# A change to a kernel

A Trainium2 kernel in raw Bass for eight cores. Each change is traced through the code before it is run; then its result is given, and at the end why.

## The inputs

From the reference program:

~~~python
kernel_name = 'mk_decoder_preln_d2_seqx_r8_25a1ff'
~~~

The reference program's inputs, by name, type and shape, before any split over the cores:

~~~text
x: float32 [16, 256, 128]
ctx_1024: float32 [16, 64, 128]
itok_BxSx64_0_2047: int32 [16, 256, 64]
mask_Bx1xSxS2_fk1: float32 [16, 1, 256, 64]
L0_attn_Wkv: float32 [128, 2048]
L0_attn_bkv: float32 [2048]
L0_attn_Wq: float32 [128, 1024]
L0_attn_bq: float32 [1024]
L0_attn_Wp: float32 [1024, 128]
L0_attn_bp: float32 [128]
L0_xattn_W_q: float32 [128, 128]
L0_xattn_W_kv_down: float32 [128, 128]
L0_xattn_W_kv_up: float32 [256, 128]
L0_xattn_W_out: float32 [128, 128]
L0_ffn_ln_scale: float32 [128]
L0_ffn_ln_bias: float32 [128]
L0_ffn_gate_w: float32 [8, 128]
L0_ffn_Wg: float32 [8, 128, 256]
L0_ffn_Wu: float32 [8, 128, 256]
L0_ffn_Wd: float32 [8, 256, 128]
L0_ffn_sWg: float32 [128, 256]
L0_ffn_sWu: float32 [128, 256]
L0_ffn_sWd: float32 [256, 128]
L1_attn_f_in_w: float32 [644, 128]
L1_attn_f_conv_w: float32 [384, 4]
L1_attn_f_conv_b: float32 [384]
L1_attn_f_dt_bias: float32 [4]
L1_attn_f_A_log: float32 [4]
L1_attn_f_Dp: float32 [4]
L1_attn_f_norm_w: float32 [256]
L1_attn_f_out_w: float32 [128, 256]
L1_attn_b_in_w: float32 [644, 128]
L1_attn_b_conv_w: float32 [384, 4]
L1_attn_b_conv_b: float32 [384]
L1_attn_b_dt_bias: float32 [4]
L1_attn_b_A_log: float32 [4]
L1_attn_b_Dp: float32 [4]
L1_attn_b_norm_w: float32 [256]
L1_attn_b_out_w: float32 [128, 256]
L1_xattn_W_q: float32 [128, 1024]
L1_xattn_W_k: float32 [128, 1024]
L1_xattn_W_v: float32 [128, 1024]
L1_xattn_W_o: float32 [1024, 128]
L1_ffn_gate_w: float32 [128, 8]
L1_ffn_gate_b: float32 [8]
L1_ffn_expert_w: float32 [8, 128, 128]
L1_ffn_expert_b: float32 [8, 128]
~~~

## The kernel

This version passes the check below. Parts that the changes do not touch are left out, as marked.

~~~python
from contextlib import ExitStack
import concourse.bass as bass
from concourse import mybir
F32 = mybir.dt.float32
F32R = mybir.dt.float32r
I32 = mybir.dt.int32
BF16 = mybir.dt.bfloat16
ALU = mybir.AluOpType
ACT = mybir.ActivationFunctionType
AX = mybir.AxisListType.X
LN_EXP = "natural_log_exp_and_others"
NCORES = 8
P = 128
BALL, S, D = 16, 256, 128
B = BALL // NCORES
U = S // P
NT = B * U
TOK = NT * P
K = 64
# ... lines 20 to 23 left out
    def sb(self, name, shape, dt=F32):
        return self.stack.enter_context(self.nc.sbuf_tensor(f"{self.prefix}_{name}", shape, dt))
    def ps(self, name, shape, dt=F32):
        return self.stack.enter_context(self.nc.psum_tensor(f"{self.prefix}_{name}", shape, dt))
    def sem(self, name):
        self.sems.append(self.nc.alloc_semaphore(f"{self.prefix}_{name}"))
        return self.sems[-1]
def bcast(ap, n, where):
    return ap.unsqueeze(where).to_broadcast(list(ap.shape[:where]) + [n] + list(ap.shape[where:]))
def product(pe, out, lhsT, rhs):
    for n, (a, b) in enumerate(((0, 1), (1, 0), (0, 0))):
        mm = pe.matmul(out, lhsT(a), rhs(b), start=(n == 0), stop=(n == 2))
# ... lines 36 to 40 left out
class Norm:
# ... lines 42 to 52 left out
    def count(self, dve, x, t):
        dve.bn_stats(self.stats[:, t, :], x).then_inc(self.sems.counted, 1)
# ... lines 55 to 60 left out
    def invert(self, act):
# ... lines 62 to 64 left out
        act.activation(self.rstd[:, :], self.ln[:, :], ACT.Exp, scale=-0.5).then_inc(self.sems.inverted, 1)
# ... lines 66 to 69 left out
class Weights:
# ... lines 71 to 76 left out
    def start(self, sp, group):
        for name in self.groups[group]:
            every = tuple(slice(None) for _ in self.dram[name].shape)
# ... lines 80 to 82 left out
def row_counter(m, w, bias):
    NEVER = -1e30
    PACK, BITS = 3, 7
    GROUPS = -(-K // PACK)
# ... lines 87 to 97 left out
    count = m.sb("count", [P, NT, GROUPS, PACK])
    log = wrap[:, :].rearrange("p (t k) -> p t k", k=K)
    step, counted, logged = m.sem("index_step"), m.sem("rows_counted"), m.sem("logged")
    named = count[:, :, :, :].rearrange("p t g r -> p t (g r)")[:, :, 0:K]
    def count_rows(dve):
# ... lines 103 to 133 left out
    def unpack(dve):
# ... lines 135 to 143 left out
        dve.tensor_copy(count[:, :, :, :].rearrange("p t g r -> p r g t"), digits[:, :, :, :]).then_inc(step, 1)
        dve.wait_ge(step, base + 5)
        dve.tensor_scalar(log, named, 1.0, None, ALU.max).then_inc(counted, 1)
        dve.tensor_scalar(bias[:, :, :], named, 0.0, NEVER, ALU.is_equal, ALU.mult).then_inc(counted, 1)
    def take_logs(act):
        act.wait_ge(counted, 1)
        act.activation(log, log, ACT.Ln).then_inc(logged, 1)
    def finish_bias(dve):
        dve.wait_ge(logged, 1)
        dve.wait_ge(counted, 2)
        dve.tensor_tensor(bias[:, :, :], bias[:, :, :], log, ALU.add).then_inc(counted, 1)
        dve.wait_ge(counted, 3)
    return count_rows, unpack, take_logs, finish_bias
def self_attention(nc, block, stack, x, ident, w, sems, own_norm, all_norm, next_norm, bias):
    H, HD = 16, 64
    HP = H // 2
    Q = B * H
    PP = P // BALL
    NALL = S // PP
    NCH = len(all_norm)
    CT = NALL // NCH
    HT = NALL // U
    NTURN = NALL // 4
    NSTEP = HT // 2
    SCALE = 1.0 / HD**0.5
    m = Scope(nc, stack, "sa", sems)
    with ExitStack() as until_queries:
        early = Scope(nc, until_queries, "sa", sems)
# ... lines 172 to 178 stand in the diff
    mh = m.sb("m_heads", [D, 4, 4, D])
# ... lines 180 to 193 stand in the diff
    own_ready, own_turned, own_high, own_low = (m.sem(n) for n in ("own_ready", "own_turned", "own_high", "own_low"))
    a_mm, a_high, a_low, qbias_mm, qbias_ready = (m.sem(n) for n in ("a_mm", "a_high", "a_low", "qbias_mm", "qbias_ready"))
    crow_mm, crow_ready, q_mm, q_ready, m_mm, m_ready = (m.sem(n) for n in ("crow_mm", "crow_ready", "q_mm", "q_ready", "m_mm", "m_ready"))
    xn_ready, xn_pool, xn_turned, xallT_ready, zeroed = (m.sem(n) for n in ("xn_ready", "xn_pool", "xn_turned", "xallT_ready", "zeroed"))
    scored, soft, exp_ready, probsT_ready = (m.sem(n) for n in ("scored", "soft", "exp_ready", "probsT_ready"))
# ... lines 199 to 207 stand in the diff
            tile = xall[:, CT * n + g, :]
            all_norm[n].tile(eng, tile, tile, g).then_inc(ready, 1)
    count_rows, unpack_counts, take_logs, finish_bias = row_counter(m, w, bias)
    @block.sync
    def _(sp):
        w.start(sp, "own")
        w.start(sp, "sa_bq")
        sp.dma_start(wqT[:, :, :], w.dram["sa_wqT"]).then_inc(qk_loaded, 16)
        sp.dma_start(wkT[:, :, :], w.dram["sa_wkT"]).then_inc(qk_loaded, 16)
        for n in range(NCH):
            sp.dma_start(xall[:, CT * n : CT * n + CT, :], w.dram["x_all"][:, CT * n : CT * n + CT, :]).then_inc(all_loaded[n], 16)
        for name in w.groups:
            if name not in ("own", "sa_bq"):
                w.start(sp, name)
    @block.gpsimd
    def _(pool):
        pool.memset(one[:, :], 1.0).then_inc(zeroed, 1)
        pool.memset(spread[:, :, :, :, :], 0.0).then_inc(zeroed, 1)
# ... lines 226 to 234 stand in the diff
        pe.wait_ge(own_ready, NT)
        for t in range(NT):
            mm = pe.transpose(ps_s[1][:, P * t : P * t + P], xn[:, t, :], ident[:, :])
        mm.then_inc(own_turned, 1)
        w.wait(pe, "sa_bq")
        bq = w["sa_bq"]
        pe.wait_ge(qk_loaded, 32)
        for n, h in enumerate(heads):
            r, c = HD * (h % 2), h // 2
            bank, at = place(h)
            mm = pe.matmul(ps_o[:, bank, P * at : P * at + P], wqT[r : r + HD, c, :], wkT[r : r + HD, c, :], start=True, stop=True)
            if n % 4 == 3:
                mm.then_inc(a_mm, 1)
        for c in range(HP):
            mm = pe.matmul(ps_x[0][:, 2 * c : 2 * c + 2], wkT[:, c, :], bq[:, c, :], start=True, stop=True)
        mm.then_inc(qbias_mm, 1)
        def turn(j):
            n, last = 4 * j // CT, (4 * j + 3) % CT
            pe.wait_ge(xn_ready, OWN_TILES * n + min(OWN_TILES, last + 1))
            if last >= OWN_TILES:
                pe.wait_ge(xn_pool, (CT - OWN_TILES) * n + last + 1 - OWN_TILES)
            if j >= 2:
                pe.wait_ge(xallT_ready, j - 1)
            else:
                pe.wait_ge(qbias_ready, 1)
            for g in range(4):
                mm = pe.transpose(ps_x[j % 2][:, P * g : P * g + P], xall[:, 4 * j + g, :], ident[:, :])
            mm.then_inc(xn_turned, 1)
        def queries(n):
            bank, at = place(heads[n])
            pe.wait_ge(a_low, bank + 1)
            if n >= 2:
                pe.wait_ge(q_ready, n - 1)
            product(pe, ps_s[n % 2][:, :], lambda half: ah[:, half, bank, at, :], lambda half: xnT[:, half, :]).then_inc(q_mm, 1)
        pe.wait_ge(own_low, 1)
# ... lines 270 to 325 stand in the diff
        own_norm.invert(act)
        act.wait_ge(own_turned, 1)
        act.activation(xnT[:, 0, :], ps_s[1][:, :], ACT.Copy).then_inc(own_high, 1)
        for n in range(4):
            act.wait_ge(a_mm, n + 1)
            act.activation(ah[:, 0, n, :, :], ps_o[:, n, :].rearrange("p (c d) -> p c d", d=D), ACT.Copy).then_inc(a_high, 1)
        act.wait_ge(qbias_mm, 1)
        act.activation(qbias[:, :], ps_x[0][:, 0:H], ACT.Copy).then_inc(qbias_ready, 1)
        act.wait_ge(qbias_ready, 1)
        all_norm[0].invert(act)
# ... lines 336 to 365 stand in the diff
        w.wait(dve, "own")
        for t in range(NT):
            own_norm.count(dve, x[:, t, :], t)
        own_norm.finish(dve)
        own_norm.ready(dve)
        for t in range(NT):
            own_norm.tile(dve, xn[:, t, :], x[:, t, :], t).then_inc(own_ready, 1)
        def statistics(n):
            dve.wait_ge(all_loaded[n], 16)
            for g in range(CT):
                all_norm[n].count(dve, xall[:, CT * n + g, :], g)
            all_norm[n].finish(dve)
        def apply(n):
            all_norm[n].ready(dve)
            normalise(dve, n, range(OWN_TILES), xn_ready)
        def split_a(n):
            dve.wait_ge(a_high, n + 1)
            dve.tensor_tensor(ah[:, 1, n, :, :], ps_o[:, n, :].rearrange("p (c d) -> p c d", d=D), ah[:, 0, n, :, :],
                              ALU.subtract).then_inc(a_low, 1)
        dve.wait_ge(own_high, 1)
        dve.tensor_tensor(xnT[:, 1, :], ps_s[1][:, :], xnT[:, 0, :], ALU.subtract).then_inc(own_low, 1)
        statistics(0)
        split_a(0)
        apply(0)
        statistics(1)
        split_a(1)
        split_a(2)
        apply(1)
        statistics(2)
        split_a(3)
        apply(2)
# ... lines 397 to 403 stand in the diff
                dve.wait_ge(soft, 6 * u)
            dve.tensor_reduce(rowmax[:, :], logits, AX, ALU.max).then_inc(soft, 1)
            dve.wait_ge(soft, 6 * u + 1)
            dve.tensor_tensor(shifted[:, :, :], logits, bcast(rowmax[:, :], BALL, 2), ALU.subtract).then_inc(soft, 1)
            dve.wait_ge(exp_ready, u + 1)
            dve.tensor_reduce(rowsum[:, :], probs[:, :, :], AX, ALU.add).then_inc(soft, 1)
            dve.wait_ge(soft, 6 * u + 3)
            dve.reciprocal(rinv[:, :], rowsum[:, :]).then_inc(soft, 1)
            dve.wait_ge(soft, 6 * u + 4)
            dve.wait_ge(zeroed, 2)
            if u:
                dve.wait_ge(probsT_ready, u)
            for e in range(2):
                pick = lambda ap: ap.rearrange("p (i e) t -> p i e t", e=2)[:, :, e, :]
# ... lines 418 to 437 stand in the diff
        _, self.experts, f = w.dram["ge_wg"].shape
        self.halves = [keep.sb(f"{n}_halves", [D, 2, self.experts, f], F32R) for n in ("wg", "wu")]
        self.w = w
        self.lnb_rows = keep.sb("ln_bias_rows", [D, P])
        self.gateS = keep.sb("gate_scaled", [D, 8])
        self.gbias = keep.sb("gate_bias", [P, 8])
        self.parts = [(n, slice(e, e + 3)) for e in range(0, self.experts, 3) for n in range(2)]
    def begin(self, m):
        self.high, self.low = m.sem("w_high"), m.sem("w_low")
        self.gate_prep, self.gbias_mm, self.gbias_ready = m.sem("gate_prep"), m.sem("gbias_mm"), m.sem("gbias_ready")
    def scale_gate(self, dve):
        self.w.wait(dve, "ge")
        dve.tensor_copy(self.lnb_rows[:, :], bcast(self.w["ge_bias"][:, 0], P, 1)).then_inc(self.gate_prep, 1)
        dve.tensor_scalar(self.gateS[:, :], self.w["ge_gateT"][:, :], self.w["ge_scale"][:, 0:1], None, ALU.mult).then_inc(self.gate_prep, 1)
    def gate_bias(self, pe, bank):
        pe.wait_ge(self.gate_prep, 2)
        pe.matmul(bank[:, 0:8], self.lnb_rows[:, :], self.w["ge_gateT"][:, :], start=True, stop=True).then_inc(self.gbias_mm, 1)
    def copy_gate_bias(self, dve, bank):
        dve.wait_ge(self.gbias_mm, 1)
        dve.tensor_copy(self.gbias[:, :], bank[:, 0:8]).then_inc(self.gbias_ready, 1)
    def copy_high(self, act, i):
        n, some = self.parts[i]
        act.activation(self.halves[n][:, 0, some, :], self.raw[n][:, some, :], ACT.Copy).then_inc(self.high, 1)
    def subtract(self, pool, i):
        n, some = self.parts[i]
        pool.wait_ge(self.high, i + 1)
        pool.tensor_tensor(self.halves[n][:, 1, some, :], self.raw[n][:, some, :], self.halves[n][:, 0, some, :], ALU.subtract).then_inc(self.low, 1)
class CrossContext:
    H, HD = 16, 64
    HP = H // 2
    SCALE = 1.0 / HD**0.5
    def __init__(self, keep, w):
        self.w = w
        self.keyed = keep.sb("keyed", [D, B, self.H, K])
        self.valued = keep.sb("valued", [P, B, self.HP, D])
        self.mask = keep.sb("mask_scaled", [P, NT, K])
    def begin(self, m):
        self.blocks = {n: m.sb(f"{n}_blocks", [P, B, self.HP, 2, K]) for n in ("key", "value")}
        self.banks = [m.ps(f"ps_w{n}", [P, 512]) for n in range(2)]
        self.zeroed, self.project_mm, self.block_ready = m.sem("zeroed"), m.sem("kv_mm"), m.sem("kv_ready")
        self.masked = m.sem("masked")
        self.fold_mm, self.folded = m.sem("fold_mm"), m.sem("folded")
    def zero(self, pool):
        for blocks in self.blocks.values():
            pool.memset(blocks[:, :, :, :, :], 0.0).then_inc(self.zeroed, 1)
# ... lines 483 to 485 left out
    def project(self, pe, which):
        if which == "value":
            pe.wait_ge(self.block_ready, 4)
        else:
            self.w.wait(pe, "xa")
        weight = self.w["xa_wk" if which == "key" else "xa_wv"]
        for c in range(self.HP):
            mm = pe.matmul(self.banks[c // 4][:, P * (c % 4) : P * (c % 4) + P], weight[:, P * c : P * c + P], self.w["ctxT"][:, :],
                           start=True, stop=True)
            if c % 4 == 3:
                mm.then_inc(self.project_mm, 1)
    def copy_blocks(self, act, which, half):
        act.wait_ge(self.zeroed, 2)
        act.wait_ge(self.project_mm, (2 if which == "value" else 0) + half + 1)
        for e in range(2):
            rows = slice(K * e, K * e + K)
            src = self.banks[half][rows, :].rearrange("p (c b k) -> p c b k", c=4, b=B)
            act.activation(self.blocks[which][rows, :, 4 * half : 4 * half + 4, e, :].rearrange("p b c k -> p c b k"), src,
                           ACT.Copy).then_inc(self.block_ready, 1)
    def fold(self, pe, j):
# ... lines 506 to 508 left out
        bank = self.banks[j % 2]
        if j < 4:
            for i in range(2):
                c = 2 * j + i
                mm = pe.matmul(bank[:, 256 * i : 256 * i + 256], self.w["xa_wqT"][:, c, :], self.blocks["key"][:, :, c, :, :], start=True, stop=True)
        else:
            b, half = (j - 4) // 2, (j - 4) % 2
            for i in range(4):
                c = 4 * half + i
                mm = pe.matmul(bank[:, D * i : D * i + D], self.blocks["value"][:, b, c, :, :].rearrange("p e k -> p (e k)"), self.w["xa_wo"][:, c, :],
                               start=True, stop=True)
        mm.then_inc(self.fold_mm, 1)
    def copy_folded(self, act, j):
        act.wait_ge(self.fold_mm, j + 1)
        bank = self.banks[j % 2]
        if j < 4:
            op = act.activation(self.keyed[:, :, 4 * j : 4 * j + 4, :].rearrange("p b (c e) k -> p c b (e k)", c=2),
                                bank[:, :].rearrange("p (c b k) -> p c b k", c=2, b=B), ACT.Copy, scale=self.SCALE)
        else:
            b, half = (j - 4) // 2, (j - 4) % 2
            op = act.activation(self.valued[:, b, 4 * half : 4 * half + 4, :], bank[:, :].rearrange("p (c d) -> p c d", d=D), ACT.Copy)
        op.then_inc(self.folded, 1)
def gathered_attention(nc, block, stack, x, ident, w, sems, norm, next_norm, bias, halves, cross):
    H, HD = 16, 8
    HP, VW = H // 2, 2 * (HD + 1)
    SCALE = 1.0 / HD**0.5
    HK = H * K
# ... lines 536 to 538 left out
    keys = m.sb("keys", [P, B, H, K])
    vals = m.sb("vals", [P, B, HP, VW])
    xn = m.sb("xn", [P, B, U, D])
    xnT = m.sb("xnT", [P, B, U * P])
    qT = m.sb("qT", [P, B, U * P])
    logits = m.sb("logits", [P, 2, H, K])
    rowmax = m.sb("rowmax", [P, 2, H])
    shifted = m.sb("shifted", [P, 2, H, K])
    probs = m.sb("probs", [P, 2, HK])
    probsT = m.sb("probsT", [P, 2, HP, P])
    rinv = m.sb("rinv", [P, 2, HP, 2])
    o = m.sb("o", [P, U, D])
    oT = m.sb("oT", [P, U, P])
    ps_s = m.ps("ps_s", [P, H, K])
    ps_p = m.ps("ps_p", [P, HP, P])
    ps_m = m.ps("ps_m", [P, 512])
    ps_o = m.ps("ps_o", [P, 512])
    halves.begin(m)
    cross.begin(m)
    ps_v = ps_s[:, 8:12, :].rearrange("p (b e) k -> p b (e k)", b=B)
    ps_q = [ps_m[:, 0 : U * P], ps_o[:, 0 : U * P]]
    ctx_mm, ctx_ready, key_mm, key_ready = (m.sem(n) for n in ("ctx_mm", "ctx_ready", "key_mm", "key_ready"))
    val_mm, val_ready, keys_ready, ones_ready = (m.sem(n) for n in ("val_mm", "val_ready", "keys_ready", "ones_ready"))
    xn_ready, xn_turned, xnT_ready, q_mm, qT_ready = (m.sem(n) for n in ("xn_ready", "xn_turned", "xnT_ready", "q_mm", "qT_ready"))
    scored, logits_ready, max_ready, shifted_ready = (m.sem(n) for n in ("scored", "logits_ready", "max_ready", "shifted_ready"))
    exp_ready, probs_turned, probsT_ready = (m.sem(n) for n in ("exp_ready", "probs_turned", "probsT_ready"))
    attended, rinv_ready, o_ready = m.sem("attended"), m.sem("rinv_ready"), m.sem("o_ready")
    o_turned, oT_ready, projected, x_out = (m.sem(n) for n in ("o_turned", "oT_ready", "projected", "x_out"))
    hmask, pmask = w["ga_hmask"], w["ga_pmask"]
    @block.gpsimd
    def _(pool):
        w.wait(pool, "ga")
        w.wait(pool, "ge")
        for h2 in range(2):
            col = vals[:, :, :, h2 * (HD + 1) + HD].rearrange("p b c -> p (b c)")
            pool.tensor_copy(col, bcast(pmask[:, h2], B * HP, 1)).then_inc(ones_ready, 1)
        cross.zero(pool)
        pool.wait_ge(key_ready, 1)
        for b in range(B):
            pool.tensor_tensor(keys[:, b, :, :], bcast(kT[:, b, :], H, 1), bcast(hmask[:, :], K, 2), ALU.mult).then_inc(keys_ready, 1)
# ... lines 579 to 582 left out
    def _(pe):
        w.wait(pe, "ga")
        pe.matmul(ps_m[:, 0 : B * K], w["ga_downT"][:, :], w["ctxT"][:, :], start=True, stop=True).then_inc(ctx_mm, 1)
        cross.project(pe, "key")
        pe.wait_ge(ctx_ready, 2)
        pe.matmul(ps_s[:, 0:B, :], w["ga_upT"][:, 0:D], cT[:, :, 0, :], start=True, stop=True).then_inc(key_mm, 1)
# ... lines 589 to 591 left out
        halves.gate_bias(pe, ps_o)
        def turn_x(b):
# ... lines 594 to 596 left out
            for u in range(U):
                mm = pe.transpose(ps_p[:, 4 * b + u, :], xn[:, b, u, :], ident[:, :])
            mm.then_inc(xn_turned, 1)
        def queries(b):
# ... lines 601 to 603 left out
            pe.matmul(ps_q[b], w["ga_qT"][:, :], xnT[:, b, :], start=True, stop=True).then_inc(q_mm, 1)
        def scores(n):
            b, u = n // U, n % U
            if n:
                pe.wait_ge(logits_ready, n)
            else:
                pe.wait_ge(val_ready, 1)
                pe.wait_ge(ones_ready, 2)
            if u == 0:
                pe.wait_ge(qT_ready, b + 1)
                pe.wait_ge(keys_ready, b + 1)
            for half in range(2):
                mm = pe.matmul(ps_s[:, 8 * half : 8 * half + 8, :], qT[:, b, P * u : P * u + P], keys[:, b, 8 * half : 8 * half + 8, :],
                               start=True, stop=True)
            mm.then_inc(scored, 1)
        def turn_probs(n):
            pe.wait_ge(exp_ready, n + 1)
            if n:
                pe.wait_ge(probsT_ready, 2 * n)
            for c in range(HP):
                mm = pe.transpose(ps_p[:, c, :], probs[:, n % 2, P * c : P * c + P], ident[:, :])
                if c % 4 == 3:
                    mm.then_inc(probs_turned, 1)
        def attend(n):
            if n:
                pe.wait_ge(o_ready, n)
            pe.wait_ge(probsT_ready, 2 * n + 2)
            for c in range(HP):
                mm = pe.matmul(ps_o[:, VW * c : VW * c + VW], probsT[:, n % 2, c, :], vals[:, n // U, c, :], start=True, stop=True)
            mm.then_inc(attended, 1)
        def turn_o(b):
            pe.wait_ge(o_ready, U * b + U)
            if b:
                pe.wait_ge(x_out, b)
# ... lines 638 to 640 left out
        def project(b):
            pe.wait_ge(oT_ready, b + 1)
            for u in range(U):
                mm = pe.matmul(ps_m[:, 256 + P * u : 256 + P * u + P], oT[:, u, :], w["ga_outT"][:, :], start=True, stop=True)
            mm.then_inc(projected, 1)
        for b in range(B):
            turn_x(b)
            queries(b)
        scores(0)
        cross.project(pe, "value")
# ... lines 651 to 674 left out
    def _(act):
        act.wait_ge(ctx_mm, 1)
        for e in range(2):
            act.activation(cT[:, :, e, :], ps_m[:, 0 : B * K].rearrange("p (b k) -> p b k", b=B), ACT.Copy).then_inc(ctx_ready, 1)
        act.wait_ge(key_mm, 1)
        act.activation(kT[:, :, :], ps_s[:, 0:B, :], ACT.Copy).then_inc(key_ready, 1)
# ... lines 681 to 683 left out
        for b in range(B):
            act.wait_ge(xn_turned, b + 1)
            act.activation(xnT[:, b, :].rearrange("p (u q) -> p u q", u=U), ps_p[:, 4 * b : 4 * b + U, :], ACT.Copy).then_inc(xnT_ready, 1)
            act.wait_ge(q_mm, b + 1)
            act.activation(qT[:, b, :], ps_q[b], ACT.Copy, scale=SCALE).then_inc(qT_ready, 1)
        for half in range(2):
            cross.copy_blocks(act, "key", half)
        halves.copy_high(act, 1)
        for half in range(2):
            cross.copy_blocks(act, "value", half)
        def exp(n):
# ... lines 695 to 697 left out
            act.activation(probs[:, n % 2, :], shifted[:, n % 2, :, :].rearrange("p h k -> p (h k)"), ACT.Exp).then_inc(exp_ready, 1)
        def copy_probs(n):
            if n >= 2:
                act.wait_ge(attended, n - 1)
            for half in range(2):
                act.wait_ge(probs_turned, 2 * n + half + 1)
                act.activation(probsT[:, n % 2, 4 * half : 4 * half + 4, :], ps_p[:, 4 * half : 4 * half + 4, :], ACT.Copy).then_inc(probsT_ready, 1)
        def copy_o(b):
            act.wait_ge(o_turned, b + 1)
            act.activation(oT[:, :, :], ps_m[:, 0:256].rearrange("p (u q) -> p u q", u=U), ACT.Copy).then_inc(oT_ready, 1)
# ... lines 708 to 730 left out
    def _(dve):
# ... lines 732 to 735 left out
        for b in range(B):
            for u in range(U):
                norm.tile(dve, xn[:, b, u, :], x[:, B * u + b, :], B * u + b).then_inc(xn_ready, 1)
# ... lines 739 to 741 left out
        src = ps_v.rearrange("p b (c e d) -> p (b c) e d", e=2, d=HD)
        dve.tensor_tensor(dst, src, bcast(bcast(pmask[:, :], HD, 2), B * HP, 1), ALU.mult).then_inc(val_ready, 1)
        def shift(n):
            b, u = n // U, n % U
            dve.wait_ge(scored, n + 1)
            if n >= 2:
                dve.wait_ge(shifted_ready, n - 1)
                dve.wait_ge(exp_ready, n - 1)
            dve.tensor_tensor(logits[:, n % 2, :, :], ps_s[:, :, :], bcast(bias[:, B * u + b, :], H, 1), ALU.add).then_inc(logits_ready, 1)
# ... lines 751 to 755 left out
        def divide(n):
            u = n % U
            dve.wait_ge(attended, n + 1)
# ... lines 759 to 761 left out
            dve.reciprocal(rinv[:, n % 2, :, :], out[:, :, :, HD]).then_inc(rinv_ready, 1)
            dve.wait_ge(rinv_ready, n + 1)
            dve.tensor_tensor(o[:, u, :].rearrange("p (c e d) -> p c e d", c=HP, e=2), out[:, :, :, 0:HD],
                              bcast(rinv[:, n % 2, :, :], HD, 3), ALU.mult).then_inc(o_ready, 1)
        def add(b):
            dve.wait_ge(projected, b + 1)
            view = x[:, :, :].rearrange("p (u b) d -> p u b d", u=U)[:, :, b, :]
            dve.tensor_tensor(view, view, ps_m[:, 256:512].rearrange("p (u d) -> p u d", u=U), ALU.add).then_inc(x_out, 1)
            dve.wait_ge(x_out, b + 1)
            for u in range(U):
                next_norm.count(dve, x[:, B * u + b, :], B * u + b)
# ... lines 773 to 782 left out
def gated_experts(nc, block, stack, x, ident, w, sems, norm, next_norm, halves):
# ... lines 784 to 787 left out
    order = w["ge_order"]
# ... lines 789 to 791 left out
    xn = m.sb("xn", [P, NT, D])
# ... lines 793 to 802 left out
    xn_ready, xn_turned = m.sem("xn_ready"), m.sem("xn_turned")
# ... lines 804 to 807 left out
    def _(pe):
# ... lines 809 to 811 left out
        mm.then_inc(xn_turned, 1)
# ... lines 813 to 817 left out
        def up(e, c):
# ... lines 819 to 821 left out
            for raw, bank in zip((wgs, wus), ps_u[c]):
                product(pe, bank[:, :], lambda half: raw[:, half, e, P * c : P * c + P], lambda half: xT[:, half, :]).then_inc(up_mm, 1)
# ... lines 824 to 839 left out
    def _(act):
# ... lines 841 to 844 left out
        act.activation(gs[:, 3, :], gs[:, 2, :], ACT.Exp, scale=-0.5).then_inc(gate_root, 1)
        act.wait_ge(xn_turned, 1)
        act.activation(xnT[:, :], ps_u[0][0][:, :], ACT.Copy).then_inc(xnT_ready, 1)
        act.activation(xT[:, 0, :], ps_u[0][0][:, :], ACT.Copy).then_inc(xT_high, 1)
        act.wait_ge(gated, 6)
        act.activation(gt[:, 3, :, :], gt[:, 2, :, :], ACT.Exp).then_inc(gate_exp, 1)
# ... lines 851 to 858 left out
    def _(dve):
# ... lines 860 to 862 left out
        for t in range(NT):
            norm.tile(dve, xn[:, t, :], x[:, t, :], t).then_inc(xn_ready, 1)
# ... lines 865 to 924 left out
        def add(e):
            dve.wait_ge(down_mm, e + 1)
            if e:
                dve.wait_ge(added, e)
            if e == 0:
                dve.tensor_tensor(x[:, :, :], x[:, :, :], ps_y[0][:, :, :], ALU.add).then_inc(added, 1)
            else:
                for t in range(NT):
                    op = dve.scalar_tensor_tensor(x[:, t, :], ps_y[e % 3][:, t, :], weight[:, t, e - 1 : e], x[:, t, :], ALU.mult, ALU.add)
                op.then_inc(added, 1)
# ... lines 935 to 947 left out
INNER, STATE, TAPS, HEADS = 256, 64, 4, 4
HEADDIM = INNER // HEADS
CONV = INNER + 2 * STATE
def state_space(nc, block, stack, x, ident, w, sems, norm, next_norm):
# ... lines 952 to 957 left out
    xn = m.sb("xn", [P, NT, D])
# ... lines 959 to 965 left out
    sc = m.sb("scores", [P, DIRS, NT, P])
# ... lines 967 to 988 left out
    padded, xn_ready, xn_turned, xnT_ready = (m.sem(n) for n in ("padded", "xn_ready", "xn_turned", "xnT_ready"))
# ... lines 990 to 1002 left out
    ps_d, ps_y, ps_e, ps_s, ps_t = banks[0:2], banks[2:4], banks[4], banks[5], banks[6:8]
# ... lines 1004 to 1039 left out
    def _(pe):
# ... lines 1041 to 1044 left out
        mm.then_inc(xn_turned, 1)
        pe.wait_ge(xnT_ready, 1)
        def project(d):
            win = w[f"{dirs[d]}_in"]
            for c in range(CH):
                if d:
                    pe.wait_ge(in_ready, CH * (d - 1) + c + 1)
                    pe.wait_ge(own_tap, CH * (d - 1) + c + 1)
                pe.matmul(ps_in[c][:, :], win[:, INNER + P * c : INNER + P * c + P], xnT[:, :], start=True, stop=True).then_inc(in_mm, 1)
            for g in range(NT):
                if d and g % 2 == 0:
                    pe.wait_ge(z_ready, 2 * (d - 1) + g // 2 + 1)
                mm = pe.matmul(ps_z[g // 2][:, INNER * (g % 2) : INNER * (g % 2) + INNER], xnT[:, P * g : P * g + P], win[:, 0:INNER], start=True, stop=True)
                if g % 2:
                    mm.then_inc(z_mm, 1)
# ... lines 1060 to 1108 left out
        def carry(v, q):
            d, g = tile(v, q)
            if q == 0:
# ... lines 1112 to 1114 left out
                pe.matmul(ps_s[0:STATE, 0:INNER], xb[:, d, g, INNER:], ud[:, :, :], start=True, stop=True).then_inc(state_mm, 1)
            else:
                pe.wait_ge(state_ready, v + 1)
                pe.matmul(ps_s[:, INNER : 2 * INNER], cs[0:STATE, d, P * g : P * g + P], st[:, :], start=True, stop=True).then_inc(inter_mm, 1)
        def turn(v, q):
            n = 2 * v + q
            pe.wait_ge(y3_ready, n + 1)
            if v:
                pe.wait_ge(out_ready, n - 1)
            for c in range(2):
                mm = pe.transpose(ps_t[q][:, P * c : P * c + P], y3[:, q, P * c : P * c + P], ident[:, :])
            mm.then_inc(turned, 1)
# ... lines 1127 to 1172 left out
    def _(act):
        norm.invert(act)
        act.wait_ge(xn_turned, 1)
        act.activation(xnT[:, :], banks[7][:, :], ACT.Copy).then_inc(xnT_ready, 1)
        w.wait(act, "ss")
        act.activation(aneg[:, :, :], w["ss_a_log"][:, :, :], ACT.Exp).then_inc(a_sem, 1)
        act.wait_ge(prep, 4)
        act.activation(small[:, 3, :, :, :], small[:, 2, :, :, :], ACT.Exp, scale=-1.0).then_inc(a_sem, 1)
        act.wait_ge(a_sem, 2)
        act.activation(small[:, 4, :, :, :], small[:, 3, :, :, :], ACT.Ln, bias=1.0).then_inc(a_sem, 1)
        act.preload_act_table(ACT.Silu)
        act.wait_ge(padded, DIRS)
        def copy_projections(d):
            for c in range(CH):
                act.wait_ge(in_mm, CH * d + c + 1)
                act.activation(pad[:, d, c, :, first(d) : first(d) + S], ps_in[c][:, :].rearrange("p (b s) -> p b s", b=B), ACT.Copy).then_inc(in_ready, 1)
                act.activation(acc[:, d, c, :, :], ps_in[c][:, :].rearrange("p (b s) -> p b s", b=B), ACT.Identity,
                               scale=conv_w(d)[:, c, TAPS - 1 : TAPS], bias=conv_b(d)[:, c : c + 1]).then_inc(own_tap, 1)
# ... lines 1191 to 1196 left out
        def copy_c(d):
            act.wait_ge(c_mm, d + 1)
            act.activation(cs[:, d, :], ps_c[:, :], ACT.Copy).then_inc(c_ready, 1)
        def copy_turned(d, g):
            act.wait_ge(turned_in, NT * d + g + 1)
            act.activation(xb[:, d, g, :], ps_turned[d][g % 2][:, 0 : INNER + STATE], ACT.Copy).then_inc(xb_ready, 1)
# ... lines 1203 to 1215 left out
        def decays(v, q):
# ... lines 1217 to 1220 left out
            act.activation(ex[:, q, :, :], ps_d[q][:, :].rearrange("p (h i) -> p h i", h=HEADS), ACT.Exp).then_inc(ex_ready, 1)
            if v:
                act.wait_ge(ud_ready if q == 0 else inter_ready, v)
            act.activation(eb[:, q, :], ps_e[:, 0:HEADS], ACT.Exp).then_inc(edge_ready, 1)
        def copy_state(v):
# ... lines 1226 to 1228 left out
            act.activation(st[:, :], ps_s[0:STATE, 0:INNER], ACT.Copy).then_inc(state_ready, 1)
        def square(v, q):
# ... lines 1231 to 1237 left out
            act.activation(yT[:, q, :, :], ps_t[q][:, 0:INNER].rearrange("p (c j) -> p c j", c=2), ACT.Copy).then_inc(yT_ready, 1)
        def copy_out(v, q):
            d, g = tile(v, q)
            act.wait_ge(out_mm, 2 * v + q + 1)
            act.activation(y_out[:, d, g, :], ps_t[q][:, INNER : INNER + D], ACT.Copy).then_inc(out_ready, 1)
# ... lines 1243 to 1267 left out
        act.activation(rms[:, :, :], ln_mean[:, :, :], ACT.Exp, scale=-0.5).then_inc(inv, 1)
    @block.vector
    def _(dve):
        norm.finish(dve)
        norm.ready(dve)
        for g in range(NT):
            t = B * (g % U) + g // U
            norm.tile(dve, xn[:, g, :], x[:, t, :], t).then_inc(xn_ready, 1)
        w.wait(dve, "ss")
        def convolve(d):
            for c in range(CH):
                dve.wait_ge(in_ready, CH * d + c + 1)
                dve.wait_ge(own_tap, CH * d + c + 1)
                for n in range(TAPS - 1):
                    at = TAPS - 1 - n if d else n
                    src, dst = pad[:, d, c, :, at : at + S], acc[:, d, c, :, :]
                    if n:
                        dve.wait_ge(conv, (TAPS - 1) * (CH * d + c) + n)
                    dve.scalar_tensor_tensor(dst, src, conv_w(d)[:, c, n : n + 1], dst, ALU.mult, ALU.add).then_inc(conv, 1)
# ... lines 1287 to 1382 left out
class ThresholdExperts:
# ... lines 1384 to 1391 left out
        self.xn = m.sb("te_xn", [P, NT, D])
# ... lines 1393 to 1398 left out
        self.xn_ready, self.xn_turned, self.xnT_ready = (m.sem(f"te_{n}") for n in ("xn_ready", "xn_turned", "xnT_ready"))
        self.logits_mm, self.gated, self.gate_exp = (m.sem(f"te_{n}") for n in ("logits_mm", "gated", "gate_exp"))
        self.turned, self.wT_ready, self.expert_mm = (m.sem(f"te_{n}") for n in ("turned", "wT_ready", "expert_mm"))
        self.summed, self.bias_mm, self.biased, self.x_out = (m.sem(f"te_{n}") for n in ("summed", "bias_mm", "biased", "x_out"))
    def tiles(self, g):
        return range(self.G * g, self.G * g + self.G)
    def some(self, g):
# ... lines 1406 to 1411 left out
    def turn(self, pe, g):
        pe.wait_ge(self.xn_ready, self.G * g + self.G)
        for i, t in enumerate(self.tiles(g)):
            mm = pe.transpose(self.ps_t[g][:, P * i : P * i + P], self.xn[:, t, :], self.ident[:, :])
        mm.then_inc(self.xn_turned, 1)
# ... lines 1417 to 1439 left out
    def copy_turned(self, act, g):
        act.wait_ge(self.xn_turned, g + 1)
        act.activation(self.xnT[:, self.some(g), :], self.ps_t[g][:, 0 : self.G * P].rearrange("p (t q) -> p t q", q=P), ACT.Copy).then_inc(self.xnT_ready, 1)
# ... lines 1443 to 1482 left out
    def sum(self, dve, t):
        E = self.E
        dve.wait_ge(self.expert_mm, t + 1)
        for e in range(E):
            into, src = self.acc[:, e % 2, t, :], self.ps_e[t % 2][:, e, :]
            if e == 0:
                op = dve.scalar_tensor_tensor(into, src, self.weight[:, t, 0:1], self.x[:, t, :], ALU.mult, ALU.add)
            elif e == 1:
                op = dve.tensor_scalar(into, src, self.weight[:, t, 1:2], None, ALU.mult)
            else:
                dve.wait_ge(self.summed, E * t + e - 1)
                op = dve.scalar_tensor_tensor(into, src, self.weight[:, t, e : e + 1], into, ALU.mult, ALU.add)
            op.then_inc(self.summed, 1)
# ... lines 1496 to 1503 left out
def cross_attention(nc, block, stack, x, ident, w, sems, norm, next_norms, cross, out_dram, stored):
    H, HP = cross.H, cross.HP
    m = Scope(nc, stack, "xa", sems)
    xn = m.sb("xn", [P, NT, D])
    xnT = m.sb("xnT", [D, NT, P])
    rowmax = m.sb("rowmax", [P, 2, H])
    shifted = m.sb("shifted", [P, 2, H, K])
    probs = m.sb("probs", [P, 2, H, K])
# ... lines 1512 to 1514 left out
    probsT = m.sb("probsT", [P, HP, P])
    ps_s = [m.ps(f"ps_s{n}", [P, H, K]) for n in range(2)]
# ... lines 1517 to 1519 left out
    xn_ready, xn_turned, xnT_ready = (m.sem(n) for n in ("xn_ready", "xn_turned", "xnT_ready"))
    scored, max_ready, shifted_ready = (m.sem(n) for n in ("scored", "max_ready", "shifted_ready"))
    exp_ready, summed, rinv_ready, normed_ready = (m.sem(n) for n in ("exp_ready", "summed", "rinv_ready", "normed_ready"))
    probs_turned, probsT_ready, attended, x_out = (m.sem(n) for n in ("probs_turned", "probsT_ready", "attended", "x_out"))
# ... lines 1524 to 1527 left out
    def scale(eng, n, done):
# ... lines 1529 to 1539 left out
    def _(pe):
# ... lines 1541 to 1545 left out
        def scores(n):
            for half in range(2):
                mm = pe.matmul(ps_s[n % 2][:, 8 * half : 8 * half + 8, :], xnT[:, n, :], cross.keyed[:, n % B, 8 * half : 8 * half + 8, :],
                               start=False, stop=True)
            mm.then_inc(scored, 1)
# ... lines 1551 to 1558 left out
        def attend(n):
            if n >= 2:
                pe.wait_ge(x_out, n - 1)
            for c in range(HP):
                if c % 4 == 0:
                    pe.wait_ge(probsT_ready, 2 * n + c // 4 + 1)
                mm = pe.matmul(ps_y[n % 2][:, 0:D], probsT[:, c, :], cross.valued[:, n % B, c, :], start=(c == 0), stop=(c == HP - 1))
            mm.then_inc(attended, 1)
# ... lines 1567 to 1647 left out
        def add(n):
            dve.wait_ge(attended, n + 1)
            dve.tensor_tensor(x[:, n, :], x[:, n, :], ps_y[n % 2][:, 0:D], ALU.add).then_inc(x_out, 1)
            dve.wait_ge(x_out, n + 1)
            next_norms[n // te.G].count(dve, x[:, n, :], n % te.G)
# ... lines 1653 to 1680 left out
GROUPS = {
# ... lines 1682 to 1692 left out
def decoder(nc, dram, out_dram):
    sems = []
    with ExitStack() as stack:
# ... lines 1696 to 1713 left out
        bias = m.sb("row_bias", [P, NT, K])
# ... lines 1715 to 1725 left out
def kernel(**inp):
# ... lines 1727 to 1730 left out
    rows = lambda v: c(np.broadcast_to(v[None], (P,) + v.shape))
# ... lines 1732 to 1778 left out
        order = np.concatenate([x[own], x[: B * n], x[B * n + B :]]).transpose(1, 0, 2).reshape(-1, P, D)
# ... lines 1780 to 1789 left out
~~~

## The check

Each version is built for the chip and then run in the instruction-level simulator with its race detector on. The run must end, and the outputs must be finite and agree with the reference within bounds. A version can fail by a data race, a semaphore race, a deadlock, NaN or inf, wrong values, a read of memory that it has not written, or a refusal by the build. The simulator fills memory that was never written with NaN and refuses most reads of bytes that still belong to an earlier tile.

## Change 1, to the kernel above

~~~diff
--- before.py
+++ after.py
@@ -172,7 +172,7 @@
         xnT = early.sb("xnT", [D, 2, NT * P], F32R)
         ah = early.sb("a_halves", [D, 2, 4, 4, D], F32R)
         wqT, wkT = early.sb("wqT", [P, HP, D]), early.sb("wkT", [P, HP, D])
-    probsT = m.sb("probsT", [P, U, HT, 4, 2 * Q])
+    probsT = m.sb("probsT", [P, U, HT, 2 * Q])
     xall = m.sb("x_all", [P, NALL, D])
     xallT = m.sb("x_all_T", [D, NALL, P])
     xn = m.sb("xn", [P, NT, D])
@@ -180,14 +180,16 @@
     qbias = m.sb("q_bias", [D, H])
     one = m.sb("one", [1, P])
     crow = m.sb("const_row", [1, D])
-    qk = m.sb("queries", [D, S, B, H])
+    qk = m.sb("queries", [D, S // 2, B, H, 2])
     shifted = m.sb("shifted", [P, 2 * HT, BALL])
     probs = m.sb("probs", [P, 2 * HT, BALL])
     rowmax = m.sb("rowmax", [P, 2 * HT])
     rowsum = m.sb("rowsum", [P, 2 * HT])
     rinv = m.sb("rinv", [P, 2 * HT])
     spread = m.sb("spread", [P, HT, 2, 2, BALL])
-    oT = qk
+    oT = qk[:, :, :, :, :].rearrange("d s b h e -> d (s b h e)").rearrange("d (b h s) -> d b h s", b=B, h=H)
+    HALVES = 2
+    IN = HT // HALVES
     ps_o = m.ps("ps_o", [P, 4, 512])
     ps_s = [m.ps(f"ps_s{u}", [P, 512]) for u in range(2)]
     ps_x = [m.ps(f"ps_x{n}", [P, 512]) for n in range(2)]
@@ -199,9 +201,19 @@
     attended, o_copied, projected, x_out = (m.sem(n) for n in ("attended", "o_copied", "projected", "x_out"))
     qk_loaded = m.sem("qk_loaded")
     all_loaded = [m.sem(f"x_all_loaded{n}") for n in range(NCH)]
+    o_copied_dve = m.sem("o_copied_dve")
+    psum_bank = [ps_o[:, n, :] for n in range(4)] + [ps_s[0][:, :], ps_s[1][:, :], ps_x[0][:, :], ps_x[1][:, :]]
+    o_banks = [[(0, 1, 2, 3), (4, 5, 6, 7)], [(1, 2, 3, 4), (5, 6, 7, 0)]]
+    y_bank = [0, 1]
+    ACT_O = [[4, 2], [4, 2]]
     def place(h):
         return 2 * (h // 2 // 4) + h % 2, h // 2 % 4
     heads = sorted(range(H), key=place)
+    def o_view(u, half, k):
+        at = P * u + PP * IN * half
+        return oT[:, :, :, at : at + PP * IN].rearrange("d b h (i k e) -> d k (b h) i e", k=PP // 2, e=2)[:, k, :, :, :]
+    def o_bank(u, half, k):
+        return psum_bank[o_banks[u][half][k]].rearrange("d (i e q) -> d q i e", e=2, q=Q)
     OWN_TILES = 5
     def normalise(eng, n, tiles, ready):
         for g in tiles:
@@ -226,9 +238,6 @@
         for n in range(NCH):
             all_norm[n].ready(pool)
             normalise(pool, n, range(OWN_TILES, CT), xn_pool)
-        pool.wait_ge(q_mm, H)
-        for u in range(U):
-            pool.memset(probsT[:, u, :, :, :], 0.0).then_inc(zeroed, 1)
     @block.tensor
     def _(pe):
         w.wait(pe, "own")
@@ -270,56 +279,81 @@
         for n in range(4):
             for j in range(4):
                 queries(4 * n + j)
-            turn(2 * n)
-            turn(2 * n + 1)
+            if n >= 2:
+                turn(2 * n - 4)
+                turn(2 * n - 3)
         w.wait(pe, "sa_vp")
         wvT, wp, bv, bp = w["sa_wvT"], w["sa_wp"], w["sa_bv"], w["sa_bp"]
-        for n, h in enumerate(heads):
-            r, c = HD * (h % 2), h // 2
-            bank, at = place(h)
-            mm = pe.matmul(ps_o[:, bank, P * at : P * at + P], wvT[r : r + HD, c, :], wp[r : r + HD, c, :], start=True, stop=True)
-            if n % 4 == 3:
-                mm.then_inc(m_mm, 1)
-        pe.wait_ge(zeroed, 1)
-        pe.wait_ge(xallT_ready, NTURN)
-        for c in range(HP):
-            pe.matmul(ps_x[0][0:1, 0:D], bv[:, c : c + 1], wp[:, c, :], start=(c == 0), stop=False)
-        pe.matmul(ps_x[0][0:1, 0:D], one[:, 0:1], bp[:, :], start=False, stop=True).then_inc(crow_mm, 1)
-        pe.wait_ge(q_ready, H)
-        for u in range(U):
-            for i in range(HT):
+        def fold_values(n):
+            for i in range(4 * n, 4 * n + 4):
+                h = heads[i]
+                r, c = HD * (h % 2), h // 2
+                at_bank, at = place(h)
+                mm = pe.matmul(ps_o[:, at_bank, P * at : P * at + P], wvT[r : r + HD, c, :], wp[r : r + HD, c, :], start=True, stop=True)
+            mm.then_inc(m_mm, 1)
+        def fold_bias():
+            pe.wait_ge(zeroed, 1)
+            pe.wait_ge(xallT_ready, NTURN)
+            for c in range(HP):
+                pe.matmul(ps_x[0][0:1, 0:D], bv[:, c : c + 1], wp[:, c, :], start=(c == 0), stop=False)
+            pe.matmul(ps_x[0][0:1, 0:D], one[:, 0:1], bp[:, :], start=False, stop=True).then_inc(crow_mm, 1)
+        def scores(u, some):
+            for i in some:
                 for k in range(4):
                     for e in range(2):
-                        s, i_all = PP * (HT * u + i) + 2 * k + e, HT * u + i
+                        s2, i_all = PP // 2 * (HT * u + i) + k, HT * u + i
                         mm = pe.matmul(ps_s[u][Q * k : Q * k + Q, BALL * (2 * i + e) : BALL * (2 * i + e) + BALL],
-                                       qk[:, s, :, :].rearrange("d b h -> d (b h)"),
+                                       qk[:, s2, :, :, e].rearrange("d b h -> d (b h)"),
                                        xallT[:, i_all, BALL * (2 * k + e) : BALL * (2 * k + e) + BALL],
                                        start=True, stop=True, skip_group_check=True)
-            mm.then_inc(scored, 1)
-        pe.wait_ge(m_ready, 4)
-        pe.wait_ge(crow_ready, 1)
-        for u in range(U):
-            pe.wait_ge(probsT_ready, u + 1)
-            for j in range(NSTEP):
-                n = NSTEP * u + j
-                if n >= 4:
-                    pe.wait_ge(o_copied, n - 3)
-                for g in range(2):
-                    mm = pe.matmul(ps_o[:, n % 4, 256 * g : 256 * g + 256], xall[:, 2 * n + g, :],
-                                   probsT[:, u, 2 * j + g, :, :].rearrange("p k q -> p (k q)"), start=True, stop=True)
-                mm.then_inc(attended, 1)
+            return mm
+        pe.wait_ge(q_ready, H)
+        pe.wait_ge(xallT_ready, NTURN // 2)
+        for n in range(4):
+            turn(4 + n)
+            scores(0, range(4 * n, 4 * n + 2))
+            fold_values(n)
+            mm = scores(0, range(4 * n + 2, 4 * n + 4))
+        mm.then_inc(scored, 1)
+        pe.wait_ge(xallT_ready, NTURN)
+        scores(1, range(HT - 2))
+        fold_bias()
+        scores(1, range(HT - 2, HT)).then_inc(scored, 1)
+        def attend(u, half):
+            if u == 0 and half == 0:
+                pe.wait_ge(m_ready, 4)
+            elif u == 0:
+                pe.wait_ge(soft, 6 + 2)
+                pe.wait_ge(crow_ready, 1)
+            elif half == 0:
+                pe.wait_ge(o_copied, sum(ACT_O[0]))
+                pe.wait_ge(o_copied_dve, 8 - sum(ACT_O[0]))
+            else:
+                pe.wait_ge(x_out, B)
+            if half == 0:
+                pe.wait_ge(probsT_ready, u + 1)
+            for i in range(IN):
+                for k in range(4):
+                    rows, i_u = slice(2 * BALL * k, 2 * BALL * k + 2 * BALL), IN * half + i
+                    mm = pe.matmul(psum_bank[o_banks[u][half][k]][:, 2 * Q * i : 2 * Q * i + 2 * Q], xall[rows, HT * u + i_u, :],
+                                   probsT[rows, u, i_u, :], start=True, stop=True)
+            mm.then_inc(attended, 1)
+        def project(u):
+            pe.wait_ge(crow_ready, 1)
+            pe.wait_ge(o_copied, sum(map(sum, ACT_O[: u + 1])))
+            pe.wait_ge(o_copied_dve, 8 * (u + 1) - sum(map(sum, ACT_O[: u + 1])))
             for b in range(B):
-                if b == 0:
-                    pe.wait_ge(o_copied, NSTEP * (u + 1))
-                t = B * u + b
-                if t >= 2:
-                    pe.wait_ge(x_out, t - 1)
-                y = ps_x[t % 2][:, 0:D]
+                y = psum_bank[y_bank[u]][:, D * b : D * b + D]
                 pe.matmul(y, one[:, :], crow[:, :], start=True, stop=False)
                 for n, h in enumerate(heads):
-                    bank, at = place(h)
-                    mm = pe.matmul(y, oT[:, P * u : P * u + P, b, h], mh[:, bank, at, :], start=False, stop=(n == H - 1))
-                mm.then_inc(projected, 1)
+                    at_bank, at = place(h)
+                    mm = pe.matmul(y, oT[:, b, h, P * u : P * u + P], mh[:, at_bank, at, :],
+                                   start=False, stop=(n == H - 1))
+            mm.then_inc(projected, 1)
+        for u in range(U):
+            attend(u, 0)
+            attend(u, 1)
+            project(u)
     @block.scalar
     def _(act):
         act.preload_act_table_set(LN_EXP)
@@ -336,30 +370,44 @@
         def copy_queries(n):
             h = heads[n]
             act.wait_ge(q_mm, n + 1)
-            act.activation(qk[:, :, :, h].rearrange("d (u s) b -> d u b s", u=U),
-                           ps_s[n % 2][:, :].rearrange("d (u b s) -> d u b s", u=U, b=B), ACT.Identity,
-                           bias=qbias[:, h : h + 1]).then_inc(q_ready, 1)
+            src = ps_s[n % 2][:, :].rearrange("d (u b s e) -> d u b s e", u=U, b=B, e=2)
+            for u in range(U):
+                op = act.activation(qk[:, S // 4 * u : S // 4 * u + S // 4, :, h, :].rearrange("d s b e -> d b s e"), src[:, u, :, :, :],
+                                    ACT.Identity, bias=qbias[:, h : h + 1])
+            op.then_inc(q_ready, 1)
+        def copy_turned(j):
+            act.wait_ge(xn_turned, j + 1)
+            act.activation(xallT[:, 4 * j : 4 * j + 4, :], ps_x[j % 2][:, :].rearrange("p (i t) -> p i t", t=P),
+                           ACT.Copy).then_inc(xallT_ready, 1)
+        def copy_values(n):
+            act.wait_ge(m_mm, n + 1)
+            act.activation(mh[:, n, :, :], ps_o[:, n, :].rearrange("p (c d) -> p c d", d=D), ACT.Copy).then_inc(m_ready, 1)
+        def soften(u):
+            act.wait_ge(soft, 6 * u + 2)
+            act.activation(probs[:, :, :], shifted[:, :, :], ACT.Exp, scale=SCALE).then_inc(exp_ready, 1)
         for n in range(4):
             for j in range(4):
                 copy_queries(4 * n + j)
             if n < NCH - 1:
                 all_norm[n + 1].invert(act)
-            for j in (2 * n, 2 * n + 1):
-                act.wait_ge(xn_turned, j + 1)
-                act.activation(xallT[:, 4 * j : 4 * j + 4, :], ps_x[j % 2][:, :].rearrange("p (i t) -> p i t", t=P),
-                               ACT.Copy).then_inc(xallT_ready, 1)
+            if n >= 2:
+                copy_turned(2 * n - 4)
+                copy_turned(2 * n - 3)
         for n in range(4):
-            act.wait_ge(m_mm, n + 1)
-            act.activation(mh[:, n, :, :], ps_o[:, n, :].rearrange("p (c d) -> p c d", d=D), ACT.Copy).then_inc(m_ready, 1)
+            copy_turned(4 + n)
+            copy_values(n)
+        soften(0)
         act.wait_ge(crow_mm, 1)
         act.activation(crow[:, :], ps_x[0][0:1, 0:D], ACT.Copy).then_inc(crow_ready, 1)
-        for u in range(U):
-            act.wait_ge(soft, 6 * u + 2)
-            act.activation(probs[:, :, :], shifted[:, :, :], ACT.Exp, scale=SCALE).then_inc(exp_ready, 1)
-        for n in range(U * NSTEP):
-            act.wait_ge(attended, n + 1)
-            act.activation(oT[:, 2 * PP * n : 2 * PP * n + 2 * PP, :, :].rearrange("d s b h -> d (s b h)"), ps_o[:, n % 4, :],
-                           ACT.Copy).then_inc(o_copied, 1)
+        def copy_o(u, half):
+            act.wait_ge(attended, 2 * u + half + 1)
+            for k in range(ACT_O[u][half]):
+                act.activation(o_view(u, half, k), o_bank(u, half, k), ACT.Copy).then_inc(o_copied, 1)
+        copy_o(0, 0)
+        soften(1)
+        copy_o(0, 1)
+        copy_o(1, 0)
+        copy_o(1, 1)
         take_logs(act)
     @block.vector
     def _(dve):
@@ -397,7 +445,7 @@
         statistics(3)
         apply(3)
         count_rows(dve)
-        for u in range(U):
+        def softmax(u):
             dve.wait_ge(scored, u + 1)
             logits = ps_s[u][:, :].rearrange("p (g t) -> p g t", t=BALL)
             if u:
@@ -418,20 +466,28 @@
                 dve.tensor_tensor(spread[:, :, e, e, :], pick(probs[:, :, :]),
                                   pick(bcast(rinv[:, :], BALL, 2)), ALU.mult).then_inc(soft, 1)
             dve.wait_ge(soft, 6 * u + 6)
-            dve.wait_ge(zeroed, 3 + u)
-            for k in range(4):
-                rows = slice(Q * k, Q * k + Q)
-                op = dve.transpose(probsT[rows, u, :, k, :].rearrange("p i (e q) -> p i e q", e=2),
-                                   spread[rows, :, :, :, :].rearrange("p i e f t -> p i e (f t)"))
-            op.then_inc(probsT_ready, 1)
+            dve.transpose(probsT[:, u, :, :].rearrange("p i (e q) -> p i e q", e=2),
+                          spread[:, :, :, :, :].rearrange("p i e f t -> p i e (f t)")).then_inc(probsT_ready, 1)
+        def copy_o(u, half):
+            dve.wait_ge(attended, 2 * u + half + 1)
+            for k in range(ACT_O[u][half], 4):
+                dve.tensor_copy(o_view(u, half, k), o_bank(u, half, k)).then_inc(o_copied_dve, 1)
+        def add(u):
+            dve.wait_ge(projected, u + 1)
+            some = slice(B * u, B * u + B)
+            dve.tensor_tensor(x[:, some, :], x[:, some, :], psum_bank[y_bank[u]][:, 0 : B * D].rearrange("p (b d) -> p b d", b=B),
+                              ALU.add).then_inc(x_out, B)
+            dve.wait_ge(x_out, B * (u + 1))
+            for t in range(B * u, B * u + B):
+                next_norm.count(dve, x[:, t, :], t)
+        softmax(0)
+        softmax(1)
+        copy_o(0, 1)
         unpack_counts(dve)
-        for t in range(NT):
-            if t == B:
-                finish_bias(dve)
-            dve.wait_ge(projected, t + 1)
-            dve.tensor_tensor(x[:, t, :], x[:, t, :], ps_x[t % 2][:, 0:D], ALU.add).then_inc(x_out, 1)
-            dve.wait_ge(x_out, t + 1)
-            next_norm.count(dve, x[:, t, :], t)
+        add(0)
+        copy_o(1, 1)
+        finish_bias(dve)
+        add(1)
 class ExpertHalves:
     def __init__(self, keep, w):
         self.raw = [w["ge_wg"], w["ge_wu"]]
~~~

### Trace

1. The hunks, in order.
 - `probsT` shrinks from `[P, U, HT, 4, 2 * Q]` to `[P, U, HT, 2 * Q]`.
 - `qk` becomes `[D, S // 2, B, H, 2]`, and `oT` is a `(b h s)` view of the same bytes. `HALVES` and `IN` are new.
 - `o_copied_dve`, `psum_bank`, `o_banks`, `y_bank`, `ACT_O`, `o_view` and `o_bank` are new.
 - Pool loses `pool.wait_ge(q_mm, H)` and the two memsets of `probsT`.
 - PE: turns move later, scores are interleaved with `fold_values`, attention uses 32-row tiles into four banks, and `project` works per u.
 - ACT: split query copies, `copy_turned`, `copy_values`, `soften`, and output copies shared with DVE.
 - DVE: `softmax` with one transpose, `copy_o`, and `add` with `then_inc(x_out, B)`.

2. Constants: S=256, BALL=16, B=2, U=2, H=16, so PP=8, NALL=32, HT=16, Q=32, NTURN=8, IN=8. `turn` and the `invert` loop agree with NCH=4 and CT=8.

3. Query layout. Score index `s2 = 4*(16u+i)+k` with element e names position 8(16u+i)+2k+e, the old s. `copy_queries` writes blocks of 64 s2 per u, with source 512 = 2·2·64·2. In `qk[:, s2, :, :, e]`, b steps 32 and h steps 2, so `(b h)` merges. Both shapes are right.

4. Output layout. `o_view` is [d, 32, 8, 2] at position 128u+64half+8i+2k+e; `o_bank` splits 512 into i=8, e=2, q=32. They match. `oT` overwrites `qk`, but each copy waits on `attended`, which PE raises after all scores, and matmuls complete in program order. That closes it.

5. Transpose. It treats 32x32 blocks independently, so `probsT[32k+16f+t, u, i, e, q]` is `spread[32k+q, i, e, f, t]`. Row 32k+16f+t of `xall` is position 2k+f, token t. Only f=e is non-zero, since `spread` is zeroed and `zeroed` 2 is awaited. The result is right, and the old zero blocks of `probsT` are no longer needed.

6. PSUM banks. Do row tiles collide? The Trainium skill's PSUM page forbids two row tiles in one bank together; here k picks both row tile and bank.
 - (0,0) writes 0-3 after `m_ready` 4.
 - (0,1) writes 4-7: bank 4 is freed by `probsT_ready` 1, bank 5 by `soft` 8, bank 6 by `crow_ready`, bank 7 by `xallT_ready` 8.
 - (1,0) writes 1-4 after `o_copied` 6 and `o_copied_dve` 2.
 - (1,1) writes 5, 6, 7, 0 after `x_out` 2.
 - `project(0)` uses bank 0 and `project(1)` bank 1, the latter after 12 and 4 copies.
 No collision follows.

7. Order of waits. ACT runs `soften(0)`, `copy_o(0,0)`, `soften(1)`, `copy_o(0,1)`. DVE in `softmax(1)` raises `soft` to 8 before it waits for `exp_ready` 2, so PE can pass (0,1). `add(0)` raises `x_out` to 2, which releases (1,1). `take_logs` comes last on ACT, and `finish_bias` follows DVE's `copy_o(1,1)`. For turns: `turn(0)` and `turn(1)` sit between query 11 and query 12 on PE, and the matching copies sit there on ACT; `split_a(3)` precedes `apply(2)`. No cycle appears.

8. `then_inc(x_out, B)` adds 2 from a compute instruction. The Trainium skill's overview says compute semaphores increment by 1. No printed line shows a builder refusal, so this remains an open risk.

9. SBUF space after the smaller `probsT`. `xnT`, `ah`, `wqT` and `wkT` are allocated by `early` inside `with ExitStack() as until_queries:`, and `probsT = m.sb(...)` stands outside that block, so the four are freed before `probsT` is placed. Bytes per partition:
 - `xnT` 2·512·4 = 4096
 - `ah` 2·16·128·4 = 16384
 - `wqT` and `wkT` 8·128·4 = 4096 each
 - total 28672.
 The old `probsT` was 2·16·4·64·4 = 32768, larger than 28672, so it alone covered the freed bytes. The removed `pool.wait_ge(q_mm, H)` before its memset fits that: `probsT` could not be touched until the early buffers had been read. The new `probsT` is 2·16·64·4 = 8192.

10. What takes the rest? With stack placement relative to the freed base: `xnT` 0-4096, `ah` 4096-20480, `wqT` 20480-24576, `wkT` 24576-28672. Now `probsT` is 0-8192, `xall` (32·128·4 = 16384) is 8192-24576, and `xallT` starts at 24576. So `xall` lies over most of `ah` and all of `wqT`, and `xallT` over `wkT`.

11. Are those uses ordered? On `sp`, `dma_start(wqT...)` is followed, with no wait, by `dma_start(xall[:, CT * n : CT * n + CT, :]...)`. Chunk 3 of `xall` is 4096 bytes at 20480-24576, exactly `wqT`. The Trainium skill's DMA page states that DMAs are unordered, even on one queue, without a completion wait. PE reads `wqT` after `qk_loaded` 32 only, while chunk 3 may be landing. ACT writes `ah[:, 0, n, ...]` over chunks 0 and 1 after `a_mm`, with no wait on `all_loaded`. DVE normalises `xall` in place while PE reads `ah` in `queries`. No line closes any of these.

12. `probsT` itself at 0-8192 is written after `scored` 1, which PE raises after all queries, so `xnT` and the first part of `ah` are already read. That part is safe.

13. Weighing. The unordered DMA writes of `wqT` and `xall` chunk 3 come first, at the kernel's start, and exist on any schedule given the freed space is reused. The exact addresses rest on the allocator reusing it in order, which the old wait on `q_mm` supports. Wrong values or NaN would follow, but the race detector should meet the overlap first. The `x_out` increment of 2 is a lesser risk of refusal. The forecast is a data race in SBUF.

Verdict before the run: it fails with a data race (chance of passing: 12 in 100).

### Result

The version failed with a data race.

~~~text
RaceCondition: Single-core race (core 0)
WRITE(sa_x_all) without proper synchronization with prior op WRITE(sa_wqT) that updates sa_qk_loaded to 16, but this WRITE only waited on sa_qk_loaded >= 0. Both are SDMA packets (numbered per (queue, engine) ring, over the whole run, in the order their producers registered them): prior is packets on HWDGE queue of SP (qSPDynamicHW) engines 0,1,2,3,4,5,6,7,8,9,10,11,12,13,14,15 (#3 on engine 0); current is packets on HWDGE queue of SP (qSPDynamicHW) engines 0,1,2,3,4,5,6,7,8,9,10,11,12,13,14,15 (#8 on engine 0): same ring (engine 0), but no packet from #3 up to (not including) #8 carries DMB o [cut]
Prior Instruction I-55 :  SP DMACopy out=[dt.float32@sa_wqT_set:[[1024, 128], [1, 1024]]] in=[dt.float32@in_sa_wqT_set:[[1024, 128], [1, 1024]]] queue=qSPDynamicHW mode=Copy oob_is_err=True cce_op=AluOpType.bypass single_packet=False ant_dge_precooked=True  update:S[sa_qk_loaded]+=16
Current Instruction I-60 :  SP DMACopy out=[dt.float32@sa_x_all_set+3072:[[4096, 128], [1, 1024]]] in=[dt.float32@in_x_all_set+3072:[[4096, 128], [1, 1024]]] queue=qSPDynamicHW mode=Copy oob_is_err=True cce_op=AluOpType.bypass single_packet=False ant_dge_precooked=True  update:S[sa_x_all_loaded3]+=16
~~~

## Trying a fix

Steps 9 to 11 found this: the message's I-60 writes `sa_x_all` at element 3072, chunk 3, over `sa_wqT`, written by I-55, with `sa_qk_loaded` awaited only at 0. The early bytes must go to buffers first written after their last early reader; `xall` must lie above them.

~~~diff
--- before.py
+++ after.py
@@ -174,14 +174,14 @@
         wqT, wkT = early.sb("wqT", [P, HP, D]), early.sb("wkT", [P, HP, D])
     probsT = m.sb("probsT", [P, U, HT, 2 * Q])
+    mh = m.sb("m_heads", [D, 4, 4, D])
+    shifted = m.sb("shifted", [P, 2 * HT, BALL])
+    probs = m.sb("probs", [P, 2 * HT, BALL])
+    xallT = m.sb("x_all_T", [D, NALL, P])
     xall = m.sb("x_all", [P, NALL, D])
-    xallT = m.sb("x_all_T", [D, NALL, P])
     xn = m.sb("xn", [P, NT, D])
-    mh = m.sb("m_heads", [D, 4, 4, D])
     qbias = m.sb("q_bias", [D, H])
     one = m.sb("one", [1, P])
     crow = m.sb("const_row", [1, D])
     qk = m.sb("queries", [D, S // 2, B, H, 2])
-    shifted = m.sb("shifted", [P, 2 * HT, BALL])
-    probs = m.sb("probs", [P, 2 * HT, BALL])
     rowmax = m.sb("rowmax", [P, 2 * HT])
     rowsum = m.sb("rowsum", [P, 2 * HT])
~~~

`probsT` and `mh` take 0-16384, `shifted` and `probs` 16384-20480, all first written after the last query. `xallT` starts at 20480, over `wqT` and `wkT` only, and is first written after `xn_turned` 1, behind their matmuls. `xall` starts at 36864, above all early bytes. The space total is unchanged. Risks left are stack placement and a fault hidden so far, such as the increment of `x_out` by 2. A pass is likely. Chance of passing: 83 in 100.

The patched version passed the check.

The pass confirms that the layout removes the reported race, and shows no fault that it hid; it was not run on a chip. The patch cures the fault by placement, adds no wait and keeps the whole change. It rests on declaration order: a later resize could bring the overlap back. "`xall` must lie above them" is too strong: any place outside the early bytes would do. The patch is a single hunk, and its moves were not tested one by one.

## Why change 1 failed

The deciding rule is on the Trainium skill's DMA page: sharing a queue does not order a later DMA's write after an earlier DMA's write, and the ordering that a kernel author has is a wait on the first one's completion semaphore. Before the change the old `probsT` protected these lines, since its full size kept each `xall` load off the freed bytes. A chip could compute wrong values, since PE reads `wqT` in the products that fill `ps_o` and could find tokens there.

The trace in hindsight. The forecast was right. Steps 9 to 11 decided it: the address sum, then the missing wait between the two loads. One statement is false. Step 11: "ACT writes `ah[:, 0, n, ...]` over chunks 0 and 1". Half 0 of `ah` is 4096 to 12288, and chunk 0 starts at 8192, so ACT's writes for n = 2 and 3 meet chunk 0 alone; chunk 1, at 12288 to 16384, lies under half 1, which DVE writes. Step 10 took it that freed space is reused in order; the message supports it. Step 8's doubt is settled for the build and simulator: the patched version keeps `then_inc(x_out, B)`. Its effect on a chip was not run. The other overlaps of step 11 were not reported, and the patched version does not have them.

To carry over. When a buffer allocated just after a freed scope shrinks, add up in bytes which later tensors slide onto the freed range, and check that each one's first write, DMA loads included, is ordered after the old owner's last use.
